# A change to a kernel

A Trainium2 kernel in raw Bass. Each change is traced through the code before it is run; then its result is given, and at the end why.

## The inputs

The reference program's inputs, by name, type and shape:

~~~text
x: float32 [8, 256, 512]
ctx_2048: float32 [8, 256, 512]
mask_Bx1x2048_bf1: bool [8, 1, 512]
mask_1x1xSxS2_fc1: float32 [1, 1, 256, 256]
mask_Bx1xSxS2_ff1: float32 [8, 1, 256, 256]
L0_xattn_Wq: float32 [256, 256]
L0_xattn_bq: float32 [256]
L0_xattn_Wk: float32 [256, 256]
L0_xattn_bk: float32 [256]
L0_xattn_Wv: float32 [256, 256]
L0_xattn_bv: float32 [256]
L1_xattn_ln1_s: float32 [512]
L1_xattn_ln1_b: float32 [512]
L1_xattn_w_qkv: float32 [512, 1536]
L1_xattn_b_qkv: float32 [1536]
L1_xattn_w_ao: float32 [512, 512]
L1_xattn_b_ao: float32 [512]
L1_xattn_ln2_s: float32 [512]
L1_xattn_ln2_b: float32 [512]
L1_xattn_w_q: float32 [512, 512]
L1_xattn_b_q: float32 [512]
L1_xattn_w_kv: float32 [512, 1024]
L1_xattn_b_kv: float32 [1024]
L1_xattn_w_co: float32 [512, 512]
L1_xattn_b_co: float32 [512]
L1_xattn_ln3_s: float32 [512]
L1_xattn_ln3_b: float32 [512]
L1_xattn_w1: float32 [512, 2048]
L1_xattn_b1: float32 [2048]
L1_xattn_w2: float32 [2048, 512]
L1_xattn_b2: float32 [512]
~~~

## The kernel

This version passes the check below. Parts that the changes do not touch are left out, as marked.

~~~python
from contextlib import ExitStack
import numpy as np
import concourse.bass as bass
from concourse import mybir
F32 = mybir.dt.float32
F32R = mybir.dt.float32r
U8 = mybir.dt.uint8
ALU = mybir.AluOpType
ACT = mybir.ActivationFunctionType
AX = mybir.AxisListType.X
P = 128
NB = 8
S = 256
D = 512
NH = 16
SB = S // P
DC = D // P
HG = 4
NG = NH // HG
QD = P // HG
HD0 = S // NH
# ... lines 22 to 28 left out
DMA = 16
NEG_LO, IS_LOW, ONE_AT, FAR_AT, FAR_OFF = range(5)
class Count:
    def __init__(self, sem, per, before=0):
        self.sem, self.per, self.before = sem, per, before
    def at(self, batch, k):
        return batch * self.per + (self.before + k)
def every_batch(eng, body):
    body(0, True, False)
    with eng.Fori(1, NB - 1) as batch:
        body(batch, False, False)
    body(NB - 1, False, True)
class Links:
    def __init__(self, sem):
        self.sem, self.n, self.base = sem, 0, 0
    def start(self, base):
        self.base, self.n = base, 0
    def after(self):
        self.n += 1
        return self.base + self.n
# ... lines 49 to 56 left out
def linked_batches(eng, sem, body, before, per):
    links = Links(sem)
    def padded(batch, first, last):
        links.start(batch * per + before)
        body(batch, first, last, links)
        if links.n < per:
            eng.sem_inc(sem, per - links.n)
            eng.wait_ge(sem, links.base + per)
        assert links.n <= per, links.n
# ... lines 66 to 88 stand in the diff
    number = {x: n for n, x in enumerate(items)}
    with ExitStack() as ctx:
        def sb(name, shape, dt=F32):
            return ctx.enter_context(nc.sbuf_tensor(name, shape, dt))
        def sem(name):
            return g["whole"].enter_context(nc.semaphore("l0_" + name))
# ... lines 95 to 101 stand in the diff
        mask = sb("mask", [P, 3, D])
        far = sb("far", [P, D])
        raw_q = sb("raw_q", [P, D])
        raw_k = sb("raw_k", [P, D])
        q1 = sb("q1", [P, RING, D], F32R)
        k1 = sb("k1", [P, RING, D], F32R)
        k2 = sb("k2", [P, RING, D], F32R)
        q2 = sb("q2", [P, 2, D], F32R)
# ... lines 110 to 120 stand in the diff
        second = sb("second", [P, SB, D])
        mean_a = sb("mean_a", [P, SB, D])
        std_a = sb("std_a", [P, SB, D])
        sums = sb("sums", [P, NB, 3, SB])
        cnt = sb("cnt", [P, NB, 2])
        x_mean = sb("x_mean", [P, NB, SB])
        x_var = sb("x_var", [P, NB, SB])
# ... lines 128 to 131 left out
        wide_rows = wide[:].rearrange("p j (h r) -> p j h r", h=HG)
# ... lines 133 to 135 left out
        s_zero = sem("zero")
        s_b0 = sem("b0")
        s_score = sem("score")
        s_max = sem("max")
        s_hi = sem("hi")
# ... lines 141 to 164 stand in the diff
        s_msq = sem("msq")
        s_relu = sem("relu")
        s_root = sem("root")
        s_xn = sem("xn")
        s_link = sem("link")
        def taken(eng, name, n):
# ... lines 171 to 176 stand in the diff
            @block.sync
            def _(eng):
                def load(b):
                    eng.dma_start(c_in[:], d["ctx"][b].rearrange("(h p) t -> p h t", p=P)).then_inc(s_load, DMA)
# ... lines 181 to 195 stand in the diff
                load(0)
# ... lines 197 to 232 stand in the diff
                def item(name, n):
                    at = number[(name, n)]
                    if at:
                        eng.wait_ge(s_free, at)
                    bank = ps[:, MB, :]
                    if name in "qk":
                        b, G = n // NG, n % NG
                        if G == 0:
                            eng.wait_ge(s_load, 3 * DMA * (b + 1))
                        for c in range(SB):
                            src = X[:, b, c, :] if name == "q" else c_in[:, c, :]
                            mm = eng.matmul(bank, (wq if name == "q" else wk)[:, c, P * G:P * (G + 1)], src,
                                            start=(c == 0), stop=(c == SB - 1))
                    elif name == "v":
                        for t in range(DC):
                            for c in range(SB):
                                mm = eng.matmul(bank[:, P * t:P * (t + 1)], c_in[:, c, P * t:P * (t + 1)],
                                                wv[:, c, P * (n % 2):P * (n % 2 + 1)], start=(c == 0), stop=(c == SB - 1))
                    elif name == "turn":
                        eng.wait_ge(s_wide, n + 1)
                        eng.matmul(bank, ident_r[:], q2[:, n % 2, :], start=True, stop=False)
# ... lines 254 to 278 stand in the diff
                        slot = n % RING if half == 0 else n % 2
                        mm = eng.matmul(ps[:, ST + i, :], lhsT[r, n % RING, P * c:P * (c + 1)], rhs[r, slot, :],
                                        start=(half == 0), stop=(half == 1))
# ... lines 282 to 297 stand in the diff
                item("q", 0)
                for w in range(GROUPS + 3):
                    for s in range(8):
                        N = 8 * w + s
                        M = N - LAG
                        if w < GROUPS:
                            if s == 0:
                                eng.wait_ge(s_k1, w + 1)
                                eng.wait_ge(s_k2, w + 1)
                                eng.wait_ge(s_q1, w + 1)
                                eng.wait_ge(s_q2, w + 1)
                            if N >= 2:
                                eng.wait_ge(s_max, N - 1)
                            scores(N, 0)
                        if 0 <= M < 8 * GROUPS:
                            if M % 8 == 0:
                                taken(eng, "turn", M // 8)
                            if M:
                                eng.wait_ge(s_exp, M)
                            turned(M, 0)
                        if w < GROUPS:
# ... lines 319 to 325 stand in the diff
            @block.vector
            def _(eng):
                links = Links(s_link)
                links.start(0)
                def masks(b):
# ... lines 331 to 333 left out
                    if b:
                        eng.wait_ge(s_k2, NG * b)
                    eng.tensor_scalar(far[:], mask[:, b % 3, :], row[:, FAR_AT:FAR_AT + 1], row[:, FAR_OFF:FAR_OFF + 1],
# ... lines 337 to 348 stand in the diff
                    taken(eng, "q", n)
                    if n >= RING:
                        eng.wait_ge(s_st, 8 * (n - RING) + 8)
                    eng.tensor_copy(q1[:, n % RING, :], raw_q[:]).then_inc(s_qhi, 1)
                def both_q(n):
                    eng.wait_ge(s_qhi, n + 1)
                    eng.scalar_tensor_tensor(out=q1[:, n % RING, :], in0=q1[:, n % RING, :].bitcast(F32),
# ... lines 356 to 364 stand in the diff
                    if n:
                        made(eng, "turn", n - 1)
                    eng.tensor_copy(wide_rows[:, :, :, HD0 + 1], nmax[:, n % 2, :, :]).then_inc(s_hi, 1)
                    eng.wait_ge(s_hi, n + 1)
                    eng.tensor_tensor(wide_rows[:, :, :, HD0 + 2], nmax[:, n % 2, :, :],
                                      wide_rows[:, :, :, HD0 + 1].bitcast(F32), ALU.subtract).then_inc(s_wide, 1)
                def values(n):
                    b, hf = n // 2, n % 2
                    made(eng, "v", n)
                    if b:
                        eng.wait_ge(s_pv, 4 * (NG * (b - 1) + 2 * hf + 2))
                    half = slice(NH // 2 * hf, NH // 2 * (hf + 1))
                    eng.tensor_tensor(v[:, :, half, 0:HD0],
                                      ps[:, MB, :].rearrange("p (c h e) -> p c h e", c=DC, e=HD0),
                                      bv0[:, P * hf:P * (hf + 1)].rearrange("p (h e) -> p h e", e=HD0)[:, None, :, :]
                                      .broadcast_to([P, DC, NH // 2, HD0]), ALU.add).then_inc(s_free, 1)
                def masked_x(b, h):
                    if h == 0:
                        made(eng, "q", NG * b + NG - 1)
                        eng.tensor_reduce(cnt[:, b, 0:1], mask[:, b % 3, :], AX, ALU.add)
                    eng.tensor_tensor_reduce(X[:, b, h, :], X[:, b, h, :], mask[:, b % 3, :], 1.0, 0.0, ALU.mult, ALU.add,
                                             sums[:, b, 0, h:h + 1]).then_inc(links.sem, 1)
                    eng.wait_ge(links.sem, links.after())
                def squares_of_x(b, h):
                    eng.tensor_tensor_reduce(scrap[:], X[:, b, h, :], X[:, b, h, :], 1.0, 0.0,
                                             ALU.mult, ALU.add, sums[:, b, 1, h:h + 1]).then_inc(links.sem, 1)
                    eng.wait_ge(links.sem, links.after())
                def moments_of_x(b):
# ... lines 393 to 400 left out
                    eng.tensor_tensor(x_var[:, b, :], x_var[:, b, :], sums[:, b, 2, :], ALU.subtract).then_inc(links.sem, 1)
                    eng.wait_ge(links.sem, links.after())
                    eng.tensor_scalar(x_var[:, b, :], x_var[:, b, :], 0.0, EPS, ALU.max, ALU.add).then_inc(s_stat, 1)
                def shares(b):
                    eng.wait_ge(s_z, DMA * (b + 1))
                    eng.reciprocal(z[:], z[:]).then_inc(s_rz, 1)
                def positive_variance(b):
                    eng.wait_ge(s_fin, FINISH * b + 3)
                    eng.tensor_scalar(std_a[:], std_a[:], 0.0, None, ALU.max).then_inc(s_relu, 1)
                def normal_x(b):
# ... lines 411 to 413 left out
                    for h in range(SB):
                        ins = eng.tensor_scalar(X[:, b, h, :], X[:, b, h, :], x_mean[:, b, h:h + 1], x_var[:, b, h:h + 1],
                                                ALU.subtract, ALU.mult)
                    ins.then_inc(s_xn, 1)
                def last_mask(b, h):
                    eng.wait_ge(s_fin, FINISH * (b + 1))
# ... lines 420 to 422 left out
                    eng.wait_ge(links.sem, links.after())
                    eng.bn_aggr(two[:], six[:]).then_inc(links.sem, 1)
                    eng.wait_ge(links.sem, links.after())
# ... lines 426 to 432 stand in the diff
                high_q(0)
                both_q(0)
                low_k(0)
                for w in range(GROUPS + 6):
                    for s in range(8):
                        if w < GROUPS:
                            maxima(8 * w + s)
# ... lines 440 to 454 stand in the diff
                            if s == 1 and b + 1 < NB:
                                masks(b + 1)
                            if s in (2, 4):
                                masked_x(b, s // 2 - 1)
                        if w % NG == 0 and 0 <= b - 1 < NB:
# ... lines 460 to 463 left out
                        if w % NG == 2 and 0 <= b - 1 < NB and s == 5:
                            shares(b - 1)
                        if w % NG == 0 and 0 <= b - 2 < NB:
# ... lines 467 to 469 left out
                                normal_x(b - 2)
                        if w % NG == 1 and 0 <= b - 2 < NB and s in (4, 5):
                            last_mask(b - 2, s - 4)
# ... lines 473 to 490 stand in the diff
                        eng.wait_ge(s_q1, n)
                    G = n % NG
                    eng.activation(raw_q[:], ps[:, MB, :], ACT.Identity, bias=b0[:, 0, G:G + 1], scale=float(HD0) ** -0.5)\
                       .then_inc(s_free, 1)
                def second_q(n):
                    taken(eng, "q", n)
                    if n >= 2:
                        made(eng, "turn", n - 2)
                    eng.activation(q2[:, n % 2, :], raw_q[:], ACT.Identity, bias=row[:, ONE_AT:ONE_AT + 1],
                                   scale=row[:, IS_LOW:IS_LOW + 1]).then_inc(s_q2, 1)
                def take_turn(n):
                    made(eng, "turn", n)
                    if n >= 2:
# ... lines 504 to 518 stand in the diff
                def roots(b):
                    eng.wait_ge(s_relu, b + 1)
                    eng.wait_ge(s_stat, b + 1)
# ... lines 522 to 528 stand in the diff
                    b = w // NG
                    for s in range(8):
# ... lines 531 to 574 stand in the diff
                        eng.tensor_tensor(second[:], second[:], rz[:], ALU.mult).then_inc(s_fin, 1)
                def finish_variance(b):
                    eng.wait_ge(s_msq, b + 1)
                    eng.wait_ge(s_fin, FINISH * b + 2)
                    eng.tensor_tensor(std_a[:], second[:], std_a[:], ALU.subtract).then_inc(s_fin, 1)
                def finish_x(b, k):
                    if k == 0:
                        eng.wait_ge(s_xn, b + 1)
                        eng.tensor_tensor(X[:, b, :, :], X[:, b, :, :], std_a[:], ALU.mult).then_inc(s_fin, 1)
                    else:
# ... lines 585 to 617 stand in the diff
        at.update({7: ("q", 0), 9: ("k", 0), 11: ("q", 1), 13: ("k", 1), 15: ("v", 0)})
    return at
def attention(nc, d, g, which):
    cross = which == "cross"
    layer = 1 if cross else 0
    STEPS, UNITS = 16, 8
    BEFORE = 5
    X, ident, sel, moments, rstd, ps = g["X"], g["ident"], g["sel"], g["moments"], g["rstd"], g["ps"]
# ... lines 626 to 629 left out
    SC, PT, OB, IB, TB = 0, 2, 4, 6, 7
    NM = NB if cross else 1
    SCALE = float(HD1) ** -0.5
    def items_of(first, last):
        at = {m: x for m, x in layer1_items(last).items() if not (first and x[0] == "out")}
        return at, {at[m]: n for n, m in enumerate(sorted(at))}
    full, full_index = items_of(False, False)
    FIRST_SHORT = 2
    ahead = [("q", 0), ("k", 0), ("v", 0), ("q", 1), ("k", 1)]
    with ExitStack() as ctx:
        def sb(name, shape, dt=F32):
            return ctx.enter_context(nc.sbuf_tensor(f"{which}_{name}", shape, dt))
        def sem(name):
            return g["whole"].enter_context(nc.semaphore(f"{which}_{name}"))
        mask = sb("mask", [P, NM, SB, S])
        off = sb("off", [P, SB, S])
        ctxT = sb("ctxT", [P, DC, S]) if cross else None
        xn = sb("xn", [P, SB, D])
        xT = sb("xT", [P, DC, S])
        low = sb("low", [P, 2, 2, S], F32R)
        high = sb("high", [P, 2, 2, S], F32R)
        q_stack = sb("q_stack", [3 * QD, HG, NG, S], F32R)
        k_stack = sb("k_stack", [3 * QD, HG, NG, S], F32R)
        v = sb("v", [P, SB, D])
        t = sb("t", [P, 2, 2, S])
        nmax = sb("nmax", [P, 4, 2])
        prob = sb("prob", [P, 2, 2, S])
        probT = sb("probT", [P, 2, HG, SB, P])
        z = sb("z", [P, 2, SB, HG])
        rz = sb("rz", [P, SB * HG])
# ... lines 660 to 676 left out
        s_exp = Count(sem("exp"), STEPS)
# ... lines 678 to 680 left out
        s_pv = Count(sem("pv"), UNITS)
        s_item = Count(sem("item"), len(full_index), BEFORE - FIRST_SHORT)
        s_free = Count(sem("free"), len(full_index), BEFORE - FIRST_SHORT)
        s_hi = Count(sem("hi"), 4)
        s_lo = Count(sem("lo"), 4)
        s_stack = {(name, n): Count(sem(f"stack_{name}{n}"), 2 * HG * DMA) for name in "qk" for n in range(2)}
        s_third = {(name, n): Count(sem(f"third_{name}{n}"), HG * DMA) for name in "qk" for n in range(2)}
        s_turned = Count(sem("turned"), 2)
        s_x = Count(sem("x"), 2)
        s_rz = Count(sem("rz"), NG)
        s_sums = Count(sem("sums"), 2 * NG)
        s_taken = Count(sem("taken"), 2 * NG)
# ... lines 693 to 721 left out
        def stack(eng, batch, name, n, parts):
            k = 0 if name == "q" else 1
            eng.wait_ge(s_lo.sem, s_lo.at(batch, 2 * n + 1 + k))
            dst, done = (q_stack, k_stack)[k], (s_third if parts == (2,) else s_stack)[name, n]
            for a in parts:
                src = ((high, low, high) if name == "q" else (high, high, low))[a]
                for h in range(HG):
                    eng.dma_start(dst[QD * a:QD * (a + 1), h, 2 * n:2 * n + 2, :].bitcast(F32),
                                  src[QD * h:QD * (h + 1), k, :, :].bitcast(F32)).then_inc(done.sem, DMA)
        def stacked(eng, batch, name, n):
            eng.wait_ge(s_stack[name, n].sem, s_stack[name, n].at(batch, 2 * HG * DMA))
            eng.wait_ge(s_third[name, n].sem, s_third[name, n].at(batch, HG * DMA))
        with nc.Block() as block:
            @block.sync
            def _(eng):
# ... lines 737 to 740 left out
                for n in range(NM):
                    src = (d["mask_cross"][n] if cross else d["mask_self"][n]).rearrange("a (j p) k -> p (a j) k", p=P)
                    eng.dma_start(mask[:, n, :, :], src).then_inc(s_in, DMA)
# ... lines 744 to 762 left out
            def _(eng):
                def scores(batch, m):
# ... lines 765 to 768 left out
                    for i in range(2):
                        mm = eng.matmul(ps[:, SC + p, S * i:S * (i + 1)], q_stack[:, 2 * p + i, T, P * j:P * (j + 1)],
                                        k_stack[:, 2 * p + i, T, :], start=True, stop=True)
                    mm.then_inc(s_score.sem, 1)
                def turn(batch, m):
# ... lines 774 to 777 left out
                    for i in range(2):
                        for c in range(SB):
                            k = SB * i + c
                            mm = eng.transpose(ps[:, PT + m % 2, P * k:P * (k + 1)], prob[:, m % 2, i, P * c:P * (c + 1)],
                                               ident[:])
                    mm.then_inc(s_turn.sem, 1)
                def pv(batch, u, first):
                    T, j = u // 2, u % 2
                    copied(eng, batch, 2 * u + 1)
                    if u % 4 == 0:
                        eng.wait_ge(s_free.sem, s_free.at(*number_of(batch, "v", u // 4)))
                    if j == 0 and not (first and T < 2):
                        eng.wait_ge(s_norm.sem, s_norm.at(batch, T - 1))
                    for c in range(SB):
                        for k in range(HG):
                            mm = eng.matmul(ps[QD * k:QD * (k + 1), OB + T % 2, P * j:P * (j + 1)],
                                            v[:, c, QD * (HG * T + k):QD * (HG * T + k + 1)], probT[:, u % 2, k, c, :],
                                            start=(c == 0), stop=(c == SB - 1))
                    mm.then_inc(s_pv.sem, 1)
                def item(name, n, own, parts=(0, 1)):
                    if 0 in parts and not (isinstance(own, int) and own == 0 and (name, n) == ahead[0]):
                        where, number = number_of(own, name, n)
                        eng.wait_ge(s_free.sem, s_free.at(where, number - 1))
                    bank = ps[:, IB, :]
                    if name in "qk":
                        if (name, n) == ("q", 0) and 0 in parts:
                            eng.wait_ge(s_x.sem, s_x.at(own, 2))
                        wt, src = (wq, xT) if name == "q" else (wk, ctxT if cross else xT)
                        if cross and name == "k" and n == 0 and 0 in parts:
                            eng.wait_ge(s_ctx.sem, s_ctx.at(own, DMA))
                        for T in parts:
                            for c in range(DC):
                                mm = eng.matmul(bank[:, S * T:S * (T + 1)], wt[:, c, P * (2 * n + T):P * (2 * n + T + 1)],
                                                src[:, c, :], start=(c == 0), stop=(c == DC - 1))
                    elif name == "v":
                        src = ctxT if cross else xT
                        for s in parts:
                            for c in range(DC):
                                mm = eng.matmul(bank[:, S * s:S * (s + 1)], src[:, c, P * s:P * (s + 1)],
                                                wv[:, c, S * n:S * (n + 1)], start=(c == 0), stop=(c == DC - 1))
                    else:
# ... lines 819 to 822 left out
                        for T in range(NG // 2 * parts[0], NG // 2 * (parts[-1] + 1)):
                            mm = eng.matmul(bank, heads[:, T, P * n:P * (n + 1)], wo[:, T, :], start=(T == 0), stop=(T == NG - 1))
                    if 1 in parts:
                        mm.then_inc(s_item.sem, 1)
                def turn_x(own, n):
# ... lines 828 to 830 left out
                    for c in range(2):
                        for s in range(SB):
                            mm = eng.transpose(ps[:, TB, S * c + P * s:S * c + P * (s + 1)],
                                               xn[:, s, P * (2 * n + c):P * (2 * n + c + 1)], ident[:])
                    mm.then_inc(s_turned.sem, 1)
                def turn_sums(batch, T, last):
                    if T == 0:
                        eng.wait_ge(s_x.sem, s_x.at(batch if last else batch + 1, 2))
                    eng.wait_ge(s_rz.sem, s_rz.at(batch, T + 1))
                    eng.wait_ge(s_taken.sem, s_taken.at(batch, 2 * T))
                    for j in range(SB):
                        mm = eng.transpose(ps[0:HG, TB, P * j:P * (j + 1)], rz[:, HG * j:HG * (j + 1)], ident[:])
                    mm.then_inc(s_sums.sem, 1)
                def spread_sums(batch, T):
                    eng.wait_ge(s_taken.sem, s_taken.at(batch, 2 * T + 1))
                    eng.matmul(ps[:, TB, 0:S], sel[:], rzT[:], start=True, stop=True).then_inc(s_sums.sem, 1)
# ... lines 847 to 853 left out
                def batch_steps(batch, first, last):
                    at, _ = items_of(first, last)
                    for m in range(STEPS):
                        eng.wait_ge(s_exp.sem, s_exp.at(batch, m + 1))
# ... lines 858 to 882 left out
            def _(eng):
# ... lines 884 to 939 left out
                def batch_steps(batch, first, last, links):
                    for m in range(STEPS):
# ... lines 942 to 971 left out
                        if (m % 4 == 2 and m > 2) or m == STEPS - 1:
                            G = NG - 1 if m == STEPS - 1 else T - 1
# ... lines 974 to 986 left out
            def _(eng):
                def probabilities(batch, m):
                    T, j, p = m // 4, m // 2 % 2, m % 2
                    eng.wait_ge(s_max.sem, s_max.at(batch, m + 1))
                    for i in range(2):
                        ins = eng.activation(prob[:, m % 2, i, :], t[:, p, i, :], ACT.Exp, scale=-1.0,
                                             bias=nmax[:, m % 4, i:i + 1],
                                             accum_out=z[:, T % 2, j, 2 * p + i:2 * p + i + 1])
                    ins.then_inc(s_exp.sem, 1)
                def take(own, name, n, first):
# ... lines 997 to 1002 left out
                    for T in range(2):
                        ins = eng.activation(low[:, k, T, :].bitcast(F32), ps[:, IB, S * T:S * (T + 1)], ACT.Identity,
                                             bias=g["b_feat"][:, 2 * layer + k, 2 * n + T:2 * n + T + 1])
# ... lines 1006 to 1013 left out
                def take_sums(batch, T):
                    eng.wait_ge(s_sums.sem, s_sums.at(batch, 2 * T + 1))
                    eng.activation(rzT[:], ps[0:HG, TB, 0:S], ACT.Copy).then_inc(s_taken.sem, 1)
# ... lines 1017 to 1076 left out
def mlp(nc, d, g):
    X, ident, moments, rstd, ps = g["X"], g["ident"], g["moments"], g["rstd"], g["ps"]
    NI = FC // 2
    RING = 2
    TURN = 3
    XB, HB, YB = 0, 2, 4
    with ExitStack() as ctx:
        def sb(name, shape, dt=F32):
            return ctx.enter_context(nc.sbuf_tensor("mlp_" + name, shape, dt))
        def sem(name):
            return g["whole"].enter_context(nc.semaphore("mlp_" + name))
# ... lines 1088 to 1290 left out
        g["ps"] = ctx.enter_context(nc.psum_tensor("ps", [P, 8, 512], F32))
# ... lines 1292 to 1361 left out
    d["sums0"] = nc.dram_tensor("sums0", (2, NH, D), F32, kind="Internal").ap()
    d["shares0"] = nc.dram_tensor("shares0", (2, NH, D), F32, kind="Internal").ap()
# ... lines 1364 to 1367 left out
~~~

## The check

Each version is built for the chip and then run in the instruction-level simulator with its race detector on. The run must end, and the outputs must be finite and agree with the reference within bounds. A version can fail by a data race, a semaphore race, a deadlock, NaN or inf, wrong values, a read of memory that it has not written, or a refusal by the build. The simulator fills memory that was never written with NaN and refuses most reads of bytes that still belong to an earlier tile. The race detector takes semaphore waits and drains, with what follows from them, as order. Queue order serves between TensorE's matmuls and transposes, except in the row-tile case below; on another engine it does not order a compute instruction's write after an earlier compute instruction's read, whatever the distance. It also counts as data races, when nothing orders them, two engines on one PSUM bank and 32-partition quadrant, reads included; two matmuls from different row tiles of one tiling mode into one bank and quadrant; and two Pool instructions in which different Q7 cores both read or both write the same 16 partitions, the cores being counted from each operand's start partition. A wait on an engine's compute instruction covers its earlier compute instructions. Most reads of SBUF or PSUM bytes last written under another tensor's name are refused, padding included.

## Change 1, to the kernel above

~~~diff
--- before.py
+++ after.py
@@ -66,23 +66,21 @@
     every_batch(eng, padded)
 def layer0(nc, d, g):
     GROUPS = NB * NG
-    LAG = 13
-    RING, SUMS, PROBS = 4, 6, 6
+    LAG = 12
+    RING, PROBS, OUTS = 4, 6, 3
     FINISH = 5
     X, ident, row, moments, ps = g["X"], g["ident"], g["row"], g["moments"], g["ps"]
     SC, ST, VB, MB = 0, 4, 6, 7
     def items_at(w, s):
-        if s == 0 and 0 <= w - 3 < GROUPS:
-            return [("z", w - 3)]
-        if s == 1 and 0 <= w - 1 < GROUPS:
+        if s in (1, 3) and w + 1 < GROUPS:
+            return [("k" if s == 1 else "q", w + 1)]
+        if s == 2 and 0 <= w - 1 < GROUPS:
             return [("turn", w - 1)]
-        if s in (2, 4) and w + 1 < GROUPS:
-            return [("k" if s == 2 else "q", w + 1)]
-        if s == 6 and w % 4 == 3 and w + 1 < GROUPS:
+        if s == 5 and w % 4 == 3 and w + 1 < GROUPS:
             return [("v", (w + 1) // 2)]
-        if s == 6 and w % 4 == 1 and w < GROUPS:
+        if s == 5 and w % 4 == 1 and w < GROUPS:
             return [("v", w // 4 * 2 + 1)]
-        if s == 6 and w == 0:
+        if s == 5 and w == 0:
             return [("v", 0)]
         return []
     items = [("k", 0), ("q", 0)] + [x for w in range(GROUPS + 3) for s in range(8) for x in items_at(w, s)]
@@ -95,7 +93,6 @@
         w0 = sb("w0", [P, SB, 2 * D + S])
         b0 = sb("b0", [P, 2, NG])
         bv0 = sb("bv0", [P, S])
-        ones = sb("ones", [P, QD])
         ident_r = sb("ident_r", [P, P], F32R)
         c_in = sb("c_in", [P, SB, D])
         m_in = sb("m_in", [P, D], U8)
@@ -110,11 +107,9 @@
         q2m = sb("q2m", [P, 2, D], F32R)
         nmax = sb("nmax", [P, 2, DC, HG])
         wide = sb("wide", [P, DC, P], F32R)
-        v = sb("v", [P, DC, NH, 2 * HD0])
+        v = sb("v", [P, DC, NH, 4 * HD0])
         prob = sb("prob", [P, PROBS, 2, D])
-        pair = sb("pair", [P, SUMS, 2, D])
-        v_out = sb("v_out", [P, 2, D])
-        z_out = sb("z_out", [P, D])
+        v_out = sb("v_out", [P, OUTS, D])
         z = sb("z", [P, NH * D // P])
         rz = sb("rz", [P, SB, D])
         mean_in = sb("mean_in", [P, SB, D])
@@ -141,24 +136,22 @@
         s_wide = sem("wide")
         s_st = sem("st")
         s_exp = sem("exp")
-        s_pair = sem("pair")
         s_pv = sem("pv")
         s_item = sem("item")
         s_free = sem("free")
         s_k1 = sem("k1")
-        s_low = sem("low")
         s_k2 = sem("k2")
         s_qhi = sem("qhi")
         s_q1 = sem("q1")
         s_q2 = sem("q2")
         s_sq = sem("squares")
         s_vout = sem("vout")
-        s_zd = sem("zd")
+        s_ones = sem("ones")
         s_z = sem("z")
         s_rz = sem("rz")
         s_rd = sem("rd")
         s_rw = sem("rw")
-        s_re = [sem(f"re{k}") for k in range(2)]
+        s_re = [sem(f"re{k}") for k in range(OUTS)]
         s_mask = sem("mask")
         s_stat = sem("stat")
         s_fin = sem("fin")
@@ -171,6 +164,8 @@
             eng.wait_ge(s_free, number[(name, n)] + 1)
         def made(eng, name, n):
             eng.wait_ge(s_item, number[(name, n)] + 1)
+        def regrouped(n, k):
+            return (n - k + OUTS) // OUTS * 6 * DMA
         def rows_of(n):
             return slice(QD * n, QD * (n + 1))
         with nc.Block() as block:
@@ -181,15 +176,19 @@
                     eng.dma_start(X[:, b, :, :], d["x"][b].rearrange("(h p) t -> p h t", p=P)).then_inc(s_load, DMA)
                     eng.dma_start(m_in[:], d["mask0"][b].broadcast_to([P, D])).then_inc(s_load, DMA)
                 def regroup(n):
-                    b, G = n // NG, n % NG
+                    b, G, p = n // (2 * NG), n // 2 % NG, n % 2
                     eng.wait_ge(s_vout, n + 1)
-                    if G == 0 and b:
+                    if G == 0 and p == 0 and b:
                         eng.wait_ge(s_fin, FINISH * (b - 1) + 3)
-                    for k in range(HG):
-                        head = HG * (G % 2) + k
+                    for k in range(2):
+                        head = HG * G + 2 * p + k
+                        at = HD0 * (head % (NH // 2))
+                        base = 2 * QD * k
+                        eng.dma_start(d["sums0"][b % 2, head:head + 1, :], v_out[base + 2 * HD0:base + 2 * HD0 + 1, n % OUTS, :])\
+                           .then_inc(s_re[n % OUTS], DMA)
                         for j, dst in enumerate((mean_in, second)):
-                            src = v_out[QD * k + HD0 * j:QD * k + HD0 * (j + 1), n % 2, :]
-                            eng.dma_start(dst[HD0 * head:HD0 * (head + 1), G // 2, :], src).then_inc(s_re[n % 2], DMA)
+                            eng.dma_start(dst[at:at + HD0, G // 2, :], v_out[base + HD0 * j:base + HD0 * (j + 1), n % OUTS, :])\
+                               .then_inc(s_re[n % OUTS], DMA)
                 for dst, src in ((w0, d["w0"]), (b0, d["b0"]), (row, d["row"]), (ident, d["ident"]), (bv0, d["bv0"]),
                                  (g["sel"], d["sel"])):
                     eng.dma_start(dst[:], src).then_inc(s_set, DMA)
@@ -197,36 +196,30 @@
                 for dst, src in ((g["gb"], d["gb"]), (g["b_feat"], d["b_feat"]), (g["b1"], d["b1"]),
                                  (g["w_self"], d["w_self"])):
                     eng.dma_start(dst[:], src).then_inc(s_big, DMA)
-                for w in range(GROUPS + 4):
-                    n = w - 3
-                    b, G = n // NG, n % NG
-                    if 0 <= n < GROUPS:
-                        taken(eng, "z", n)
-                        for k in range(HG):
-                            eng.dma_start(d["sums0"][b % 2, HG * G + k:HG * G + k + 1, :], z_out[QD * k:QD * k + 1, :])\
-                               .then_inc(s_zd, DMA)
-                        if G == NG - 1:
-                            eng.wait_ge(s_zd, (n + 1) * HG * DMA)
-                            eng.dma_start(z[:], d["sums0"][b % 2].rearrange("h (a e) -> (h a) e", a=P // NH))\
-                               .then_inc(s_z, DMA)
+                for w in range(GROUPS + 3):
                     if w % NG == 2 and w + 2 < GROUPS:
                         made(eng, "k", w + 1)
                         eng.wait_ge(s_mask, w // NG + 1)
                         load(w // NG + 1)
-                    if 0 <= n < GROUPS and G == NG - 1:
-                        eng.wait_ge(s_rz, b + 1)
-                        eng.dma_start(d["shares0"][b % 2].rearrange("h (a e) -> (h a) e", a=P // NH), z[:])\
-                           .then_inc(s_rd, DMA)
-                        if b:
-                            eng.wait_ge(s_fin, FINISH * (b - 1) + 2)
-                        eng.wait_ge(s_rd, (b + 1) * DMA)
-                        for c in range(SB):
-                            eng.dma_start(rz[:, c, :], d["shares0"][b % 2, NH // 2 * c:NH // 2 * (c + 1), None, :]
-                                          .broadcast_to([NH // 2, HD0, D])).then_inc(s_rw, DMA)
-                    if 0 <= n < GROUPS and G == 0:
-                        regroup(n)
-                    if 0 <= n + 1 < GROUPS and (n + 1) % NG:
-                        regroup(n + 1)
+                    if 0 <= w - 2 < GROUPS:
+                        n = w - 2
+                        b, G = n // NG, n % NG
+                        regroup(2 * n)
+                        regroup(2 * n + 1)
+                        if G == NG - 1:
+                            for k in range(OUTS):
+                                eng.wait_ge(s_re[k], regrouped(2 * n + 1, k))
+                            eng.dma_start(z[:], d["sums0"][b % 2].rearrange("h (a e) -> (h a) e", a=P // NH))\
+                               .then_inc(s_z, DMA)
+                            eng.wait_ge(s_rz, b + 1)
+                            eng.dma_start(d["shares0"][b % 2].rearrange("h (a e) -> (h a) e", a=P // NH), z[:])\
+                               .then_inc(s_rd, DMA)
+                            if b:
+                                eng.wait_ge(s_fin, FINISH * (b - 1) + 2)
+                            eng.wait_ge(s_rd, (b + 1) * DMA)
+                            for c in range(SB):
+                                eng.dma_start(rz[:, c, :], d["shares0"][b % 2, NH // 2 * c:NH // 2 * (c + 1), None, :]
+                                              .broadcast_to([NH // 2, HD0, D])).then_inc(s_rw, DMA)
                 eng.wait_ge(s_big, 4 * DMA)
             @block.tensor
             def _(eng):
@@ -254,25 +247,19 @@
                         for j in range(DC):
                             mm = eng.matmul(bank[:, P * j:P * (j + 1)], wide[:, j, :], ident_r[:], start=False,
                                             stop=(j == DC - 1))
-                    else:
-                        eng.wait_ge(s_pair, 4 * n + 4)
-                        for u in range(2):
-                            for k in range(HG):
-                                mm = eng.matmul(ps[rows_of(k), MB, :], ones[:], pair[:, (4 * n + 2 * u + k // 2) % SUMS, k % 2, :],
-                                                start=(u == 0), stop=(u == 1))
                     mm.then_inc(s_item, 1)
                 def scores(N, half):
-                    n, j, p = N // 8, N % 8 // 2, N % 2
+                    n, j, p = N // 8, N % 4, N % 8 // 4
                     for i in range(2):
                         r = rows_of(2 * p + i)
                         lhsT, rhs = (q1, k1) if half == 0 else (q2, k2)
                         slot = n % RING if half == 0 else n % 2
-                        mm = eng.matmul(ps[:, SC + 2 * p + i, :], lhsT[r, slot, P * j:P * (j + 1)], rhs[r, n % RING, :],
+                        mm = eng.matmul(ps[:, SC + 2 * (N % 2) + i, :], lhsT[r, slot, P * j:P * (j + 1)], rhs[r, n % RING, :],
                                         start=(half == 0), stop=(half == 1))
                     if half:
                         mm.then_inc(s_score, 1)
                 def turned(M, half):
-                    n, c, p = M // 8, M % 8 // 2, M % 2
+                    n, c, p = M // 8, M % 4, M % 8 // 4
                     for i in range(2):
                         r = rows_of(2 * p + i)
                         lhsT, rhs = (k1, q1) if half == 0 else (k2, q2m)
@@ -282,16 +269,17 @@
                     if half:
                         mm.then_inc(s_st, 1)
                 def weighted(M):
-                    n, c = M // 8, M % 8 // 2
+                    n, c, p = M // 8, M % 4, M % 8 // 4
                     b, G = n // NG, n % NG
-                    eng.wait_ge(s_exp, M + 2)
                     if c == 0:
                         eng.wait_ge(s_sq, 2 * b + G // 2 + 1)
-                        if n:
-                            eng.wait_ge(s_vout, n)
-                    for k in range(HG):
-                        mm = eng.matmul(ps[rows_of(k), VB, :], v[:, c, HG * G + k, :], prob[:, (M + k // 2) % PROBS, k % 2, :],
-                                        start=(c == 0), stop=(c == DC - 1))
+                        if 2 * n + p:
+                            eng.wait_ge(s_vout, 2 * n + p)
+                    for m in range(M, M + 2):
+                        eng.wait_ge(s_exp, m + 1)
+                        for k in range(2):
+                            mm = eng.matmul(ps[2 * QD * k:2 * QD * (k + 1), VB, :], v[:, m % 4, HG * G + 2 * p + k, :],
+                                            prob[:, m % PROBS, k, :], start=(m % 4 == 0), stop=(m % 4 == 3))
                     mm.then_inc(s_pv, 1)
                 eng.wait_ge(s_set, 6 * DMA)
                 item("k", 0)
@@ -319,7 +307,7 @@
                             scores(N, 1)
                         if 0 <= M < 8 * GROUPS:
                             turned(M, 1)
-                        if s % 2 and 0 <= M - 2 < 8 * GROUPS:
+                        if s % 2 == 0 and 0 <= M - 2 < 8 * GROUPS:
                             weighted(M - 2)
                         for name, n in items_at(w, s):
                             item(name, n)
@@ -337,12 +325,17 @@
                                       ALU.mult, ALU.add).then_inc(links.sem, 1)
                     eng.wait_ge(links.sem, links.after())
                 def high_k(n):
-                    taken(eng, "k", n)
+                    made(eng, "k", n)
                     if n >= RING:
                         eng.wait_ge(s_st, 8 * (n - RING) + 8)
-                    eng.tensor_copy(k1[:, n % RING, :], raw_k[:]).then_inc(s_k1, 1)
+                    eng.tensor_scalar(k1[:, n % RING, :], ps[:, MB, :], b0[:, 1, n % NG:n % NG + 1], None, ALU.add)\
+                       .then_inc(s_k1, 1)
+                    eng.wait_ge(s_k1, n + 1)
+                    eng.scalar_tensor_tensor(out=raw_k[:], in0=ps[:, MB, :], scalar=b0[:, 1, n % NG:n % NG + 1],
+                                             in1=k1[:, n % RING, :].bitcast(F32), op0=ALU.add, op1=ALU.subtract)\
+                       .then_inc(s_free, 1)
                 def low_k(n):
-                    eng.wait_ge(s_low, n + 1)
+                    taken(eng, "k", n)
                     eng.scalar_tensor_tensor(out=k2[:, n % RING, :], in0=raw_k[:], scalar=row[:, IS_LOW:IS_LOW + 1], in1=far[:],
                                              op0=ALU.mult, op1=ALU.add).then_inc(s_k2, 1)
                 def high_q(n):
@@ -356,9 +349,9 @@
                                              scalar=row[:, NEG_LO:NEG_LO + 1], in1=raw_q[:], op0=ALU.mult, op1=ALU.add)\
                        .then_inc(s_q1, 1)
                 def maxima(N):
-                    n, j, p = N // 8, N % 8 // 2, N % 2
+                    n, j, p, at = N // 8, N % 4, N % 8 // 4, SC + 2 * (N % 2)
                     eng.wait_ge(s_score, N + 1)
-                    eng.tensor_reduce(nmax[:, n % 2, j, 2 * p:2 * p + 2], ps[:, SC + 2 * p:SC + 2 * p + 2, :], AX, ALU.max,
+                    eng.tensor_reduce(nmax[:, n % 2, j, 2 * p:2 * p + 2], ps[:, at:at + 2, :], AX, ALU.max,
                                       negate=True).then_inc(s_max, 1)
                 def spread_maxima(n):
                     eng.wait_ge(s_max, 8 * n + 8)
@@ -426,7 +419,7 @@
                     eng.tensor_scalar(moments[:, b, h, :], two[:], 1.0, None, ALU.mult)
                 eng.wait_ge(s_set, 6 * DMA)
                 eng.tensor_scalar(b0[:, 0, :], b0[:, 0, :], float(HD0) ** -0.5, None, ALU.mult).then_inc(s_b0, 1)
-                eng.memset(ones[:], 1.0)
+                eng.memset(v[:, :, :, 2 * HD0:4 * HD0], 1.0).then_inc(s_ones, 1)
                 eng.tensor_copy(ident_r[:], ident[:])
                 masks(0)
                 high_k(0)
@@ -440,15 +433,16 @@
                         if s == 7 and w < GROUPS:
                             spread_maxima(w)
                         if w + 1 < GROUPS:
+                            if s == 2:
+                                high_k(w + 1)
                             if s == 3:
-                                high_k(w + 1)
+                                low_k(w + 1)
+                            if s == 4:
+                                high_q(w + 1)
                             if s == 5:
-                                high_q(w + 1)
-                            if s == 6:
                                 both_q(w + 1)
-                                low_k(w + 1)
-                        if s == 7:
-                            for name, n in items_at(w, 6):
+                        if s == 6:
+                            for name, n in items_at(w, 5):
                                 values(n)
                         b = w // NG
                         if w % NG == 3 and b < NB:
@@ -473,18 +467,10 @@
             @block.scalar
             def _(eng):
                 def exponentials(M):
-                    n, r = (M - PROBS) // 8, (M - PROBS) % 8
                     eng.wait_ge(s_st, M + 1)
                     if M >= PROBS:
                         eng.wait_ge(s_pv, (M - PROBS) // 2 + 1)
-                        eng.wait_ge(s_pair, 4 * n + 2 * (r // 4) + r % 2 + 1)
                     eng.activation(prob[:, M % PROBS, :, :], ps[:, ST:ST + 2, :], ACT.Exp).then_inc(s_exp, 1)
-                def take_k(n):
-                    made(eng, "k", n)
-                    if n:
-                        eng.wait_ge(s_k2, n)
-                    G = n % NG
-                    eng.activation(raw_k[:], ps[:, MB, :], ACT.Identity, bias=b0[:, 1, G:G + 1]).then_inc(s_free, 1)
                 def take_q(n):
                     made(eng, "q", n)
                     if n:
@@ -504,15 +490,10 @@
                         eng.wait_ge(s_st, 8 * (n - 2) + 8)
                     eng.activation(q2m[:, n % 2, :], ps[:, MB, :], ACT.Copy).then_inc(s_free, 1)
                 def take_values(n):
-                    eng.wait_ge(s_pv, 4 * n + 4)
-                    if n >= 2:
-                        eng.wait_ge(s_re[n % 2], (n // 2) * 2 * HG * DMA)
-                    eng.activation(v_out[:, n % 2, :], ps[:, VB, :], ACT.Copy).then_inc(s_vout, 1)
-                def take_sums(n):
-                    made(eng, "z", n)
-                    if n:
-                        eng.wait_ge(s_zd, n * HG * DMA)
-                    eng.activation(z_out[:], ps[:, MB, :], ACT.Copy).then_inc(s_free, 1)
+                    eng.wait_ge(s_pv, 2 * n + 2)
+                    if n >= OUTS:
+                        eng.wait_ge(s_re[n % OUTS], n // OUTS * 6 * DMA)
+                    eng.activation(v_out[:, n % OUTS, :], ps[:, VB, :], ACT.Copy).then_inc(s_vout, 1)
                 def mean_squared(b):
                     eng.wait_ge(s_fin, FINISH * b + 1)
                     eng.activation(std_a[:], mean_a[:], ACT.Square).then_inc(s_msq, 1)
@@ -522,7 +503,6 @@
                     eng.activation(std_a[:], std_a[:], ACT.Sqrt)
                     eng.activation(x_var[:, b, :], x_var[:, b, :], ACT.Sqrt).then_inc(s_root, 1)
                 eng.wait_ge(s_b0, 1)
-                take_k(0)
                 take_q(0)
                 second_q(0)
                 for w in range(GROUPS + 6):
@@ -531,44 +511,30 @@
                         M = 8 * w + s - LAG
                         if 0 <= M < 8 * GROUPS:
                             exponentials(M)
-                        if s == 0 and 0 <= w - 3 < GROUPS:
-                            take_sums(w - 3)
-                        if s == 1 and 0 <= w - 1 < GROUPS:
+                        if s in (1, 5) and 0 <= w - 2 < GROUPS:
+                            take_values(2 * (w - 2) + s // 4)
+                        if s == 2 and 0 <= w - 1 < GROUPS:
                             take_turn(w - 1)
                         if w + 1 < GROUPS:
-                            if s == 2:
-                                take_k(w + 1)
+                            if s == 3:
+                                take_q(w + 1)
                             if s == 4:
-                                take_q(w + 1)
-                            if s == 5:
                                 second_q(w + 1)
-                        if s == 6 and 0 <= w - 2 < GROUPS:
-                            take_values(w - 2)
                         if s == 3 and w % NG == 3 and 0 <= b - 1 < NB:
                             mean_squared(b - 1)
                         if s == 3 and w % NG == 0 and 0 <= b - 2 < NB:
                             roots(b - 2)
             @block.gpsimd
             def _(eng):
-                def low(n):
-                    eng.wait_ge(s_k1, n + 1)
-                    eng.tensor_tensor(raw_k[:], raw_k[:], k1[:, n % RING, :].bitcast(F32), ALU.subtract).then_inc(s_low, 1)
                 def squares(n):
                     taken(eng, "v", n)
                     half = slice(NH // 2 * (n % 2), NH // 2 * (n % 2 + 1))
                     vv = v[:, :, half, 0:HD0]
                     eng.tensor_tensor(v[:, :, half, HD0:2 * HD0], vv, vv, ALU.mult).then_inc(s_sq, 1)
-                def pairs(n, u, p):
-                    at, M = 4 * n + 2 * u + p, 8 * n + 4 * u + p
-                    eng.wait_ge(s_exp, M + 3)
-                    if at >= SUMS:
-                        made(eng, "z", (at - SUMS) // 4)
-                    eng.tensor_tensor(pair[:, at % SUMS, :, :], prob[:, M % PROBS, :, :], prob[:, (M + 2) % PROBS, :, :],
-                                      ALU.add).then_inc(s_pair, 1)
                 def finish_shares(b, k):
                     if k == 0:
-                        for n in range(2):
-                            eng.wait_ge(s_re[n], (b + 1) * NG // 2 * 2 * HG * DMA)
+                        for k in range(OUTS):
+                            eng.wait_ge(s_re[k], regrouped(2 * NG * b + 2 * NG - 1, k))
                         eng.wait_ge(s_rw, (b + 1) * SB * DMA)
                         eng.tensor_tensor(mean_a[:], mean_in[:], rz[:], ALU.mult).then_inc(s_fin, 1)
                     else:
@@ -585,33 +551,22 @@
                         eng.wait_ge(s_fin, FINISH * b + 4)
                         eng.tensor_tensor(X[:, b, :, :], X[:, b, :, :], mean_a[:], ALU.add).then_inc(s_fin, 1)
                 eng.memset(wide[:].bitcast(F32), 0.0).then_inc(s_zero, 1)
-                low(0)
+                eng.wait_ge(s_ones, 1)
                 for w in range(GROUPS + 6):
                     b = w // NG
-                    if 0 <= w - 2 < GROUPS:
-                        pairs(w - 2, 0, 1)
-                    if w == 1:
+                    if w == 0:
                         squares(0)
                     if w % NG == 3 and 0 <= b - 1 < NB:
                         finish_shares(b - 1, 0)
                         finish_shares(b - 1, 1)
-                    if 0 <= w - 2 < GROUPS:
-                        pairs(w - 2, 1, 0)
-                    if w + 1 < GROUPS:
-                        low(w + 1)
-                    if 0 <= w - 2 < GROUPS:
-                        pairs(w - 2, 1, 1)
-                    if w % NG == 3 and 0 <= b - 1 < NB:
                         finish_variance(b - 1)
+                    if w % NG == 0 and 0 < b < NB:
+                        squares(2 * b)
                     if w % NG == 0 and 0 <= b - 2 < NB:
                         finish_x(b - 2, 0)
                         finish_x(b - 2, 1)
-                    if w % NG == 0 and 0 < b < NB:
-                        squares(2 * b)
                     if w % NG == 2 and b < NB:
                         squares(2 * b + 1)
-                    if 0 <= w - 1 < GROUPS:
-                        pairs(w - 1, 0, 0)
 def layer1_items(last):
     at = {1: ("v", 1), 3: ("out", 0), 5: ("out", 1)}
     if not last:
~~~

### Trace

1. Hunks in order.
 - Constants: LAG 13→12, SUMS gone, OUTS=3; `items_at` reorders bank MB (7) as k s1, turn s2, q s3, v s5, with "z" gone.
 - Buffers: `ones`, `pair`, `z_out` removed; `v` is 64 wide per head; `v_out` has 3 slots.
 - Semaphores: pair, low, zd out; `s_ones` in; `s_re` ×3.
 - Sync: regroup works per head pair; sums go straight to DRAM.
 - Tensor: j/p order swapped, SC banks by N%2, `weighted` writes two 64-partition halves of VB (6).
 - Vector: `high_k` reads PSUM; memset of v's ones; slots moved.
 - Scalar: no take_k or take_sums; `take_values` per pair.
 - Pool: the loop holds only squares and the finish work.

2. Space. pair (24 KiB), z_out (2 KiB) and ones go; v grows 8→16 KiB and v_out 4→6 KiB per partition. The total shrinks.

3. Layout. HD0=16, so rows 64k+0..15 are values, 16..31 squares, 32..63 sums. `matmul(ps[64k:64k+64, VB], v[:, m%4, 4G+2p+k, :], prob[:, m%6, k, :])` has a 128-row contraction and distinct column halves. `start=(m % 4 == 0)` clears only its own quadrants. All 128 rows of VB are written before the copy. Regroup uses head=4G+2p+k, at=16·(head%8), column G//2=head//8, consistent with rows_of(2p+i) in scores.

4. Are v's ones and squares present before PE reads them? The memset increments s_ones, Pool waits on it before squares(0), and PE waits s_sq≥1 before weighted(0). Pool's wait follows only its own memset of wide, so there is no circle.

5. SC banks. scores(3) uses rows 0/32 and scores(5) rows 64/96, both in banks 2,3: different row tiles. scores(5) first waits s_max≥4, so maxima(3), which waited for score 3, is done. For N=7→9 the wait is s_max≥8. In ST, turned(4) changes row tile after turned(3), but waits s_exp≥4. Ordered.

6. VB and prob. Group g=M//4. weighted(4) waits s_vout≥1; take_values(0) waits s_pv≥2, the pairs (0,1),(2,3). At w=2: PE s0 issues weighted(2), ACT s1 runs take_values(0), PE s2 issues weighted(4). exp(6) overwrites slot 0 after s_pv≥1; exp(11) waits s_pv≥3, the pair (4,5). The last call, weighted(254), comes at 8w+s=268, w=33, s=4, inside GROUPS+3=35.

7. The removed take_k waited s_k2≥n before rewriting raw_k. Does DVE's own rewrite race with low_k(n-1)'s read? high_k(n) waits `made(eng, "k", n)`. PE issues item k(w+1) at s=1, after `eng.wait_ge(s_k2, w + 1)` at s=0. The item therefore follows low_k(w), and the write is ordered. high_k's second instruction waits s_k1≥n+1 for k1. It has one PSUM tensor input, the other in SBUF, both starting at partition 0; low_k waits `taken`, the increment on that second instruction. ACT's raw_q rewrite against second_q(n-1) is covered likewise by PE's s_q2 wait before item q.

8. MB handoffs at w. PE: k s1, turn s2, q s3, v s5. Turn waits for k's free: DVE high_k at s2 comes after maxima(8w+2), whose scores PE issued before the turn item. q waits for take_turn, which follows exp(8w-10), turned at PE s2. v waits for take_q at ACT s3. k(w+2) waits for values at DVE s6. turned(8(w-1)) at s4 has its turn from s2. spread_maxima(w) at s7 finds turn(w-1) made. No cycle.

9. nmax reuse. maxima(8n) overwrites slot n%2 read by spread_maxima(n-2). PE waited s_wide≥n-1 for turn(n-2) at w=n-1, before scores(8n), which maxima awaits. Closed.

10. v rewrite. values(2) at w=3,s6 waits s_pv≥8; weighted(14) is the eighth, at w=3,s4. values(3) at w=5,s6 waits 16; weighted(30) is at w=5,s4. weighted(32) at w=5,s6 waits s_sq≥3: squares(2) is Pool w=4. weighted(48) at w=7,s6 needs squares(3), Pool w=6. weighted(64) at w=9,s6 needs squares(4), Pool w=8, behind finish_variance(0).

11. s_re arithmetic. Each regroup makes 2·3=6 DMAs, 96 counts. regrouped(7,k) gives 3,3,2 regroups, matching {0,3,6},{1,4,7},{2,5}; for n=15, 6,5,5. take_values(10) waits s_re[1]≥288, regroups 1,4,7. Can a later regroup satisfy Pool's wait early? Sync itself waits all three counts before z, and regroup(8) comes later. regroup(n) also waits for vout(n), which waited for regroup(n-3). Intermediate increments cannot substitute. The inner `for k in range(OUTS)` in finish_shares rebinds k, but the branch is already chosen.

12. Does Sync deadlock? At w=5 it issues regroup(6),(7), then z, waiting s_rz≥1 from DVE shares(0) at w=6,s5. Meanwhile ACT take_values(8),(9) need regroups 5,6, already issued. Next, w=6: load(2), needed by PE at w=7,s1, is ahead of regroup(8). regroup(8) waits s_fin≥3, finish_variance(0), needing mean_squared(0) at ACT w=7,s3. Before that ACT has take_values(10), needing regroup(7), issued. take_values(11), needing regroup(8), comes at s5, after mean_squared. PE weighted(44) at w=7,s2 needs only vout 11, the copy of group 10. Batch 1 repeats: take_values(18) needs 15, take_values(19) needs 16 after mean_squared(1). Tight but acyclic.

13. load(2) overwrites c_in after k(7) at w=6,s1; v(3) was at w=5,s5, earlier on PE. m_in is guarded by s_mask.

14. finish_shares(1) rewrites mean_a read by finish_x(0,1). last_mask(0) on DVE at w=9 waits s_fin≥5, shares(1) follows at w=10, Sync waits s_rz, its broadcast raises s_rw, and Pool waits s_rw. That chain closes the reuse. DRAM sums0 is read after all s_re counts; its parity reuse follows s_rz. z is reloaded only after s_rd. rz waits s_fin 5(b-1)+2.

15. The tail: Pool's w reaches 37, with finish_shares(7) at 35 and finish_x(7) at 36; take_values(63) is at w=33.

16. No printed line leaves a fault open. The riskiest new access is DVE's rewrite of raw_k, closed by `made(eng, "k", n)` through PE's s_k2 wait; the tightest liveness point is take_values(11) behind regroup(8), closed by mean_squared two steps earlier. Hidden lines in masks and the finish code are a residual risk. The forecast is a pass.

Verdict before the run: it passes the check (chance of passing: 83 in 100).

### Result

The version failed with a data race.

~~~text
RaceCondition: Single-core race (core 0)
WRITE(wide) without proper synchronization with prior op WRITE(wide) which is Pool instruction #5, but this WRITE is only synchronized with Pool instructions through #4.
Prior Instruction I-7626 :  PL Memset out=[dt.float32@wide_set:[[512, 128], [1, 512]]] mode=Const constant=0  update:S[l0_zero]++1
Current Instruction I-4875 : DVE TensorCopy wait:S[l0_max]>=8 out=[dt.float32r@wide_set+17:[[512, 128], [32, 16]]] in=[dt.float32@nmax_set:[[32, 128], [1, 16]]]  update:S[l0_hi]++1
~~~

## Trying a fix

Pool's instruction #5 is `eng.memset(wide[:].bitcast(F32), 0.0).then_inc(s_zero, 1)`. The DVE TensorCopy with `S[l0_max]>=8` is the first write of `spread_maxima(0)`, column 17 = HD0 + 1 of each 32. DVE is known to be behind Pool only through #4. No printed line waits on `s_zero`. Before the change `low(0)` stood after the memset on Pool, and DVE's `low_k(0)` waited `s_low`, which covered the memset. The change removed `low` and `s_low`; `s_ones` runs from DVE to Pool, the opposite way. DVE needs a wait for `s_zero` before its first write of `wide`. One wait in DVE's prologue serves every group and, through `s_wide`, PE's reads; a wait on PE for `s_zero` would leave the reader ordered only.

~~~diff
--- before.py
+++ after.py
@@ -422,4 +422,5 @@
                 eng.memset(v[:, :, :, 2 * HD0:4 * HD0], 1.0).then_inc(s_ones, 1)
                 eng.tensor_copy(ident_r[:], ident[:])
+                eng.wait_ge(s_zero, 1)
                 masks(0)
                 high_k(0)
~~~

DVE now passes `s_zero` before `spread_maxima(0)`, so the memset precedes both column writes of `wide`. No circle arises: Pool issues the memset before its `s_ones` wait, and DVE increments `s_ones` before the new wait. `s_zero` rises once, so its count is right, and no space is added. The other orders that `s_low`, `s_pair` and the z items gave have replacements in the printed lines; a second fault in left-out lines remains possible. Chance of passing: 88 in 100.

The patched version passed the check.

The run confirms that one DVE wait on `s_zero` removes the race and that nothing else fails the check; the patched version was not run on a chip. The patch cures the fault. Its place is earlier than needed: `masks(0)`, `high_k(0)` and the rest of DVE's work before `spread_maxima(0)` may no longer overlap the memset, though they do not touch `wide`. The remark that a wait on PE "would leave the reader ordered only" holds for a wait placed at the turn item. A PE wait for `s_zero` before `item("k", 0)` would order DVE's writes as well, since `high_k(0)` waits for that item.

## Why change 1 failed

The check states the rule that decides the case: a wait on an engine's compute instruction covers its earlier compute instructions. The passing kernel lived on that cover, since `eng.wait_ge(s_low, n + 1)`, meant for `raw_k`, also ordered the memset queued before `low(0)`.

The Trainium skill's architecture overview says that engines run independently and that unsynchronised access to the same memory is a real hazard. A late memset could erase the maxima columns on a chip. Pool issues it before its loop and DVE writes only at s = 7 of w = 0, so a loss would need a very late memset; no run on a chip measured this.

The trace in hindsight. Step 4 passed the place: "Pool's wait follows only its own memset of wide, so there is no circle." It checked that memset for deadlock, never for who orders it before DVE's writes. Step 7 listed the wait that left with `take_k`, but no step listed the one that left with Pool's `low`. Step 1 noted that the semaphore went ("pair, low, zd out"), and no step asked what its wait had covered besides `raw_k`.

Tracing DVE up to `spread_maxima(0)` would have shown the gap. Its waits on q, k and v items lead to PE and ACT. PE's first wait on Pool's `s_sq` belongs to `weighted(0)`, at w = 1, s = 6, and so comes too late to order DVE's write at w = 0, s = 7.

Step 16's "No printed line leaves a fault open" is therefore false. The recounts in steps 6, 10, 11 and 12 hold, and the patched version showed no second fault.

To carry over. When a change removes a cross-engine wait, list the earlier instructions of the awaited engine that the wait also covered, initial memsets among them. For each one whose bytes another engine touches in conflict, find another order, direct or through a chain of waits, before that access.
